# Shorter tail between attention and experts: last routing group sent from its own rows, last norm interleaved, weight split moved ahead of gating

A Trainium2 kernel in raw Bass, reviewed for correctness before it was run.

## The reference

~~~python
import numpy as np
import jax
import jax.numpy as jnp
def _softmax(x, axis=-1):
    return jax.nn.softmax(x, axis=axis)
def _gelu(x):
    return jax.nn.gelu(x, approximate=True)
def _silu(x):
    return jax.nn.silu(x)
def _sigmoid(x):
    return jax.nn.sigmoid(x)
def _layernorm(x, axis=-1, eps=1e-05):
    m = jnp.mean(x, axis=axis, keepdims=True)
    v = jnp.var(x, axis=axis, keepdims=True)
    return (x - m) / jnp.sqrt(v + eps)
def _scatter_add(tgt, idx, src, axis=0):
    return tgt.at[idx].add(src)
def _segment_sum(src, seg, n):
    return jax.ops.segment_sum(src, seg, n)
kernel_name = 'mk_seq_preln_d1_jaxref_r8_dd3721'
def setup_inputs(seed: int=0):
    np.random.seed(seed)
    _w = jnp.asarray
    def _L0_attn_setup():
        import jax, jax.numpy as jnp
        import numpy as np
        B, L, D_IN, D_OUT, H, WIN = (1, 256, 128, 128, 16, 64)
        D_H = D_OUT // H
        key = jax.random.key(seed)
        ks = jax.random.split(key, 5)
        s = 0.02
        return {'x': jax.random.normal(ks[0], (B, L, D_IN), dtype=jnp.float32), 'Wq': jax.random.normal(ks[1], (D_IN, D_OUT), dtype=jnp.float32) * s, 'Wk': jax.random.normal(ks[2], (D_IN, D_OUT), dtype=jnp.float32) * s, 'Wv': jax.random.normal(ks[3], (D_IN, D_OUT), dtype=jnp.float32) * s, 'Wo': jax.random.normal(ks[4], (D_OUT, D_IN), dtype=jnp.float32) * s}
    _L0_attn_in = _L0_attn_setup()
    def _L0_ffn_setup():
        import jax, jax.numpy as jnp
        import numpy as np
        TOP_K = 2
        CAPACITY_FACTOR = 1.0
        key = jax.random.key(seed)
        ks = jax.random.split(key, 4)
        sl, bs, hs, ffn, E = (256, 8, 128, 512, 8)
        x = jax.random.normal(ks[0], (sl, bs, hs), dtype=jnp.float32)
        w_router = jax.random.normal(ks[1], (hs, E), dtype=jnp.float32) * 0.02
        w1 = jax.random.normal(ks[2], (E, hs, ffn), dtype=jnp.float32) * 0.02
        w2 = jax.random.normal(ks[3], (E, ffn, hs), dtype=jnp.float32) * 0.02
        bias = jnp.zeros((1, 1, hs), dtype=jnp.float32)
        return {'x': x, 'w_router': w_router, 'w1': w1, 'w2': w2, 'bias': bias}
    _L0_ffn_in = _L0_ffn_setup()
    _d = {'L0_attn_x': _L0_attn_in['x'], 'L0_attn_Wq': _L0_attn_in['Wq'], 'L0_attn_Wk': _L0_attn_in['Wk'], 'L0_attn_Wv': _L0_attn_in['Wv'], 'L0_attn_Wo': _L0_attn_in['Wo'], 'L0_ffn_w_router': _L0_ffn_in['w_router'], 'L0_ffn_w1': _L0_ffn_in['w1'], 'L0_ffn_w2': _L0_ffn_in['w2'], 'L0_ffn_bias': _L0_ffn_in['bias']}
    _x0 = _d['L0_attn_x']
    _d['L0_attn_x'] = jax.random.normal(jax.random.fold_in(jax.random.key(seed), 1), (8, 1024, 128), dtype=_x0.dtype)
    del _x0
    return _d
def reference(L0_attn_x, L0_attn_Wq, L0_attn_Wk, L0_attn_Wv, L0_attn_Wo, L0_ffn_w_router, L0_ffn_w1, L0_ffn_w2, L0_ffn_bias):
    def _L0_attn_ref(x, Wq, Wk, Wv, Wo):
        import jax, jax.numpy as jnp
        import numpy as np
        B, L, D_IN, D_OUT, H, WIN = (1, 256, 128, 128, 16, 64)
        D_H = D_OUT // H
        Bx, Lx, _ = x.shape
        W = min(WIN, Lx)
        scale = D_H ** (-0.5)
        def split_heads(t):
            return t.reshape(Bx, Lx, H, D_H).transpose(0, 2, 1, 3)
        q = split_heads(x @ Wq)
        k = split_heads(x @ Wk)
        v = split_heads(x @ Wv)
        offsets = jnp.arange(W) - (W - 1)
        idx = jnp.arange(Lx)[:, None] + offsets[None, :]
        invalid = idx < 0
        idx = jnp.clip(idx, 0, Lx - 1)
        k_win = jnp.take(k, idx, axis=2)
        v_win = jnp.take(v, idx, axis=2)
        scores = jnp.einsum('bhld,bhlwd->bhlw', q, k_win) * scale
        scores = jnp.where(invalid[None, None, :, :], -jnp.inf, scores)
        attn = jax.nn.softmax(scores, axis=-1)
        ctx = jnp.einsum('bhlw,bhlwd->bhld', attn, v_win)
        ctx = ctx.transpose(0, 2, 1, 3).reshape(Bx, Lx, D_OUT)
        return ctx @ Wo
    def _L0_ffn_ref(x, w_router, w1, w2, bias):
        import jax, jax.numpy as jnp
        import numpy as np
        TOP_K = 2
        CAPACITY_FACTOR = 1.0
        sl, bs, hs = x.shape
        E = w_router.shape[1]
        xf = x.reshape(-1, hs)
        T = xf.shape[0]
        capacity = int(CAPACITY_FACTOR * TOP_K * T / E)
        scores = jax.nn.softmax(xf @ w_router, axis=-1)
        expert_weights, top_experts = jax.lax.top_k(scores, TOP_K)
        flat_e = top_experts.reshape(-1)
        flat_w = expert_weights.reshape(-1)
        N = flat_e.shape[0]
        order = jnp.argsort(flat_e, stable=True)
        bin_ids = flat_e[order]
        tpe = jnp.zeros((E,), jnp.int32).at[flat_e].add(1)
        starts = jnp.cumsum(tpe) - tpe
        offsets = jnp.arange(N) - starts[bin_ids]
        valid = offsets < capacity
        slot = jnp.where(valid, bin_ids * capacity + offsets, E * capacity)
        src = order // TOP_K
        xb = jnp.zeros((E * capacity + 1, hs), x.dtype).at[slot].set(xf[src])
        xb = xb[:-1].reshape(E, capacity, hs)
        h = jax.nn.gelu(jnp.einsum('ech,ehf->ecf', xb, w1))
        y = jnp.einsum('ecf,efh->ech', h, w2).reshape(E * capacity, hs)
        yv = jnp.where(valid[:, None], y[jnp.minimum(slot, E * capacity - 1)], 0.0)
        out = jnp.zeros((T, hs), x.dtype).at[src].add(flat_w[order][:, None] * yv)
        return out.reshape(sl, bs, hs) + bias
    x = L0_attn_x
    x = x + _L0_attn_ref(_layernorm(x, axis=-1), L0_attn_Wq, L0_attn_Wk, L0_attn_Wv, L0_attn_Wo)
    x = x + _L0_ffn_ref(_layernorm(x, axis=-1), L0_ffn_w_router, L0_ffn_w1, L0_ffn_w2, L0_ffn_bias)
    return x
_drawn_inputs = setup_inputs
def setup_inputs(seed=0):
    import zlib
    import numpy as np
    out = dict(_drawn_inputs(seed))
    spreads = {'L0_ffn_bias': (0.0, 0.1)}
    factors = {'L0_attn_Wq': 8.0,
     'L0_attn_Wk': 8.0,
     'L0_attn_Wv': 8.0,
     'L0_attn_Wo': 7.971,
     'L0_ffn_w_router': 5.303,
     'L0_ffn_w1': 4.756,
     'L0_ffn_w2': 4.689}
    for name, (base, spread) in spreads.items():
        noise = np.random.default_rng([zlib.crc32(name.encode()), seed]).standard_normal(out[name].shape)
        drawn = base * np.exp(spread * noise) if base else spread * noise
        out[name] = jnp.asarray(drawn.astype(out[name].dtype))
    for name, factor in factors.items():
        out[name] = (out[name] * factor).astype(out[name].dtype)
    return out
~~~

## The kernel before

This version passed the check below.

Parts that the change does not touch are left out, as marked.

~~~python
import concourse.bass as bass
from concourse import mybir
from contextlib import ExitStack
F32 = mybir.dt.float32
F32R = mybir.dt.float32r
BF16 = mybir.dt.bfloat16
I32 = mybir.dt.int32
U32 = mybir.dt.uint32
ALU = mybir.AluOpType
ACT = mybir.ActivationFunctionType
AX = mybir.AxisListType
BATCH, SEQ, D = 8, 1024, 128
H, DH, WIN = 16, 8, 64
E, TOPK, F = 8, 2, 512
T = BATCH * SEQ
CAP = TOPK * T // E
P = 128
NTILE = T // P
NPAIR = NTILE // 2
PAIRS_PER_SEQ = SEQ // (2 * P)
GROUP = SEQ // P
NGROUP = NTILE // GROUP
BLK = WIN
UNITS = 8
HP = H // 2
QUADS = 4
HQ = H // QUADS
VW = 2 * DH + 2
ROW = D + E + 1
SPP = CAP // P
LEAD = 3
FRONT = 4
NEG = -1.0e30
EPS = 1e-5
MAGIC = float(0x5F3759DF)
LOWEST = -104.0
FC = F // P
ROUTED_AT = PAIRS_PER_SEQ - 2
START = 2
CHUNKS = SPP // 4
ADDED = 16 * 4 * CHUNKS // 2
def moe_block_kernel(nc, x, wq, wk, wv, wo, w_router, w1, w2, bias, out):
    ctx = ExitStack()
    with ctx:
        def sb(name, shape, dt=F32):
            return ctx.enter_context(nc.sbuf_tensor(name, shape, dt))
        def sem(name):
            return ctx.enter_context(nc.semaphore(name))
        slots_dram = nc.dram_tensor("slots_dram", (E * CAP, ROW), F32, kind="Internal").ap()
# ... lines 50 to 96 left out
        r_cnt = sb("r_cnt", [P, E])
        send_rows = sb("send_rows", [P, GROUP, ROW])
        slot_id = sb("slot_id", [P, 2, GROUP], I32)
        w1_sb = sb("w1_sb", [P, 2, F])
        w2_sb = sb("w2_sb", [P, 2, FC, D])
        xg = sb("xg", [P, 2, SPP, ROW])
        w1_hl = sb("w1_hl", [P, 2, 2, F], F32R)
        xT_hl = sb("xT_hl", [P, 2, 2, 4 * P], F32R)
        y_sb = sb("y_sb", [P, 2, 4, D])
        with nc.sbuf_tensor("x_sb", [P, FRONT + NTILE + 2 * 3, D], F32) as x_sb:
            pass
        hT = sb("hT", [P, 2, FC, 4 * P])
        bank = [ctx.enter_context(nc.psum_tensor(f"bank{i}", [P, 512], F32)) for i in range(8)]
        scores = bank[0:4]
        pt_ps = bank[4]
        o_ps = bank[5:7]
        misc = bank[7]
        COUNTS = 256
        CTX_T, ATT = 0, 256
        def ctx_view(s):
            return o_ps[s][:, 0:2 * HP * VW].rearrange("p (j c) -> p j c", c=VW)
        ld_w = sem("ld_w")
        ld_x = [sem(f"ld_x{i}") for i in range(2)]
        c_pool = sem("c_pool")
        c_dve = sem("c_dve")
        dve_chain = sem("dve_chain")
        d_init = sem("d_init")
        s_xn = sem("s_xn")
        s_xn2 = sem("s_xn2")
        s_xnT = sem("s_xnT")
        s_xnT_sb = sem("s_xnT_sb")
# ... lines 128 to 144 left out
        s_x2 = sem("s_x2")
        s_xn2T = sem("s_xn2T")
        s_xn2T_sb = sem("s_xn2T_sb")
        s_lg = sem("s_lg")
# ... lines 149 to 186 left out
        def _(sp):
            xr = x.rearrange("b (s p) d -> p (b s) d", p=P)
            sp.dma_start(x_sb[:, FRONT:FRONT + 16, :], xr[:, 0:16, :]).then_inc(ld_x[0], 16)
            for src, dst in ((wq, wq_sb), (wk, wk_sb), (wv, wv_sb), (w_router, wr_sb)):
                sp.dma_start(dst[:, :], src).then_inc(ld_w, 16)
            wo4 = wo.rearrange("(j two d) n -> two j d n", two=2, d=DH)
            for two in range(2):
                for j in range(HP):
                    sp.dma_start(wo_sb[j * DH:(j + 1) * DH, two, :], wo4[two, j]).then_inc(ld_w, 16)
            sp.dma_start(bias_sb[:, :], bias.rearrange("a b d -> (a b) d").to_broadcast([P, D])).then_inc(ld_w, 16)
            sp.dma_start(x_sb[:, FRONT + 16:FRONT + NTILE, :], xr[:, 16:NTILE, :]).then_inc(ld_x[1], 16)
            sp.wait_ge(c_pool, 20)
            for e in range(E):
# ... lines 200 to 203 left out
            out_tiles = out[0:T, :].rearrange("(t p) d -> p t d", p=P)
            def keep_rows(n):
                sp.wait_ge(s_xn2, n + 1)
                sp.dma_start(rows_sb[:, bass.ds(2 * n, 2), 0:D], xn2[:, :, :]).then_inc(s_rows, 16)
            def stage(g, n):
                sp.wait_ge(s_rows, START + 16 * (n + 1))
                sp.sem_inc(s_turn_sp, 1)
                sp.wait_ge(s_slot, g + 1)
                sp.dma_start(send_rows[:, :, :],
                             rows_sb[:, bass.ds(FRONT + g * GROUP, GROUP), :]).then_inc(s_send, 16)
            def put_out(n):
                sp.wait_ge(s_xbias, n + 1)
                sp.dma_start(out_tiles[:, bass.ds(2 * n, 2), :],
                             xbias[:, bass.ds(n % 2, 1)].rearrange("p o s d -> p (o s) d")).then_inc(s_out, 16)
            def pair(n, g=None):
                put_out(n - 1)
                keep_rows(n)
                if g is not None:
                    stage(g, n)
            keep_rows(0)
            walk(sp, pair)
            put_out(NPAIR - 1)
            keep_rows(NPAIR)
            keep_rows(NPAIR + 1)
            stage(NGROUP - 1, NPAIR + 1)
            slots_e = slots_dram.rearrange("(e p j) w -> p e (j w)", e=E, p=P)
            w1_e = w1.rearrange("e h f -> h e f")
            w2_e = w2.rearrange("e (c p) h -> p e c h", p=P)
            def load_weights(e, r):
                sp.dma_start(w1_sb[:, r:r + 1, :], w1_e[:, bass.ds(e, 1), :]).then_inc(ld_e[r], 16)
                sp.dma_start(w2_sb[:, r:r + 1, :, :], w2_e[:, bass.ds(e, 1)]).then_inc(ld_e[r], 16)
            def load_slots(e, r):
                for c in range(CHUNKS):
                    sp.dma_start(xg[:, r:r + 1, 4 * c:4 * c + 4, :].rearrange("p o j w -> p o (j w)"),
                                 slots_e[:, bass.ds(e, 1), 4 * c * ROW:4 * (c + 1) * ROW]).then_inc(ld_g[r][c], 16)
            load_weights(0, 0)
            load_weights(1, 1)
            sp.wait_ge(s_out, START + 16 * NPAIR)
            sp.wait_ge(d_init, 16 * (E + 1))
            sp.wait_ge(s_scat, 16 * TOPK * NTILE)
            load_slots(0, 0)
            load_slots(1, 1)
# ... lines 246 to 255 left out
        def _(pool):
            pool.memset(ident[:, :], 0.0).then_inc(c_pool, 1)
            pool.memset(headmask[:, :], 1.0).then_inc(c_pool, 1)
            pool.memset(blocksel[:, :], 0.0).then_inc(c_pool, 1)
            pool.memset(window[:, :, :, :], 0.0).then_inc(c_pool, 1)
            pool.wait_ge(c_pool, 4)
            pool.affine_select(out=ident[:, :], in_=ident[:, :], compare_op=ALU.not_equal, fill=1.0, base=0,
                               pattern=[[-1, P]], channel_multiplier=1).then_inc(c_pool, 1)
            pool.affine_select(out=headmask[:, :], in_=headmask[:, :], compare_op=ALU.is_ge, fill=0.0, base=0,
# ... lines 265 to 280 left out
            def late_constants():
                pool.memset(empty_rows[:, :, :], 0.0).then_inc(c_pool, 1)
                pool.memset(before[:, :], 1.0).then_inc(c_pool, 1)
                pool.iota(rows_sb[:, FRONT:FRONT + NTILE, ROW - 1].bitcast(I32), pattern=[[P, NTILE]], base=0,
                          channel_multiplier=1).then_inc(c_pool, 1)
                pool.iota(erank[:, :], pattern=[[-1, E]], base=E, channel_multiplier=0,
                          allow_small_or_imprecise_dtypes=True).then_inc(c_pool, 1)
                pool.iota(eslot[:, :], pattern=[[CAP, E]], base=0, channel_multiplier=0,
                          allow_small_or_imprecise_dtypes=True).then_inc(c_pool, 1)
                pool.wait_ge(c_pool, 18)
                pool.iota(empty_rows[:, :, ROW - 1].bitcast(I32), pattern=[[1, SPP]], base=T,
                          channel_multiplier=SPP).then_inc(c_pool, 1)
                pool.affine_select(out=before[:, :], in_=before[:, :], compare_op=ALU.is_gt, fill=0.0, base=0,
                                   pattern=[[1, P]], channel_multiplier=-1).then_inc(c_pool, 1)
            def spread_queries(m, s):
                q = qT[:, bass.ds(m % 2, 1), s * P:(s + 1) * P].rearrange("p o (b q) -> p (o b) q", b=2)
                pool.tensor_tensor(out=qbd[s][:, :, :, :],
                                   in0=q.unsqueeze(2).to_broadcast([P, 2, HQ, BLK]),
                                   in1=quadmask[:, :].unsqueeze(1).unsqueeze(3).to_broadcast([P, 2, HQ, BLK]),
                                   op=ALU.mult).then_inc(s_qbd, 1)
            def send(tiles):
                for j in tiles:
                    for k in range(2):
                        pool.indirect_dma_start(
                            out=slots_dram,
                            out_offset=bass.IndirectOffsetOnAxis(ap=slot_id[:, k, j:j + 1].bitcast(U32), axis=0),
                            in_=send_rows[:, j, :],
                            in_offset=None, bounds_check=E * CAP - 1, oob_is_err=False).then_inc(s_scat, 16)
            def pair(n, g=None):
                pool.wait_ge(s_q_sb, n + 2)
                pool.wait_ge(s_scores, UNITS * n + 4)
                spread_queries(n + 1, 0)
                if g is not None:
                    pool.wait_ge(s_send, 16 * g + 16)
                    pool.sem_inc(s_turn_pool, 1)
                    send(range(GROUP // 2))
                pool.wait_ge(s_scores, UNITS * n + 8)
                spread_queries(n + 1, 1)
            def leave(n):
                pool.wait_ge(s_x2, START + 2 * n + 2)
                pool.wait_ge(s_out, START + 16 * n)
                pool.tensor_tensor(out=xbias[:, bass.ds(n % 2, 1)].rearrange("p o s d -> p (o s) d"),
                                   in0=x_sb[:, bass.ds(2 * n + FRONT, 2), :],
                                   in1=bias_sb[:, :].unsqueeze(1).to_broadcast([P, 2, D]),
                                   op=ALU.add).then_inc(s_xbias, 1)
            pool.wait_ge(c_dve, 2)
            pool.wait_ge(s_q_sb, 1)
            spread_queries(0, 0)
            spread_queries(0, 1)
            late_constants()
            pool.wait_ge(ld_w, 16 * 21)
            pair(0)
            with pool.Fori(1, PAIRS_PER_SEQ) as n:
                pair(n)
                leave(n - 1)
            pool.wait_ge(d_init, 16 * (E + 1))
            with pool.Fori(1, BATCH) as b:
                for i in range(PAIRS_PER_SEQ):
                    n = b * PAIRS_PER_SEQ + i
                    pair(n, b - 1 if i == ROUTED_AT + 1 else None)
                    leave(n - 1)
                send(range(GROUP // 2, GROUP))
                pool.wait_ge(s_scat, 16 * TOPK * GROUP * b)
                pool.sem_inc(s_sent, 1)
            leave(NPAIR - 1)
            pool.wait_ge(s_send, 16 * NGROUP)
            send(range(GROUP))
            def add_results(ee, r):
                for c in range(CHUNKS):
                    pool.wait_ge(f_y_sb, 2 + (2 * ee + r) * CHUNKS + c + 1)
                    pool.sem_inc(s_turn_pool, 1)
                    pool.wait_ge(d_init, 16 * (E + 1))
                    for k in range(4):
                        pool.indirect_dma_start(
                            out=out,
                            out_offset=bass.IndirectOffsetOnAxis(
                                ap=xg[:, r, 4 * c + k, ROW - 1:ROW].bitcast(U32), axis=0),
                            in_=y_sb[:, c % 2, k, :],
                            in_offset=None, bounds_check=T + CAP - 1, oob_is_err=True,
                            compute_op=ALU.add).then_inc(f_add[c % 2], 16)
                pool.wait_ge(f_add[0], ADDED * (2 * ee + r + 1))
                pool.sem_inc(s_turn_pool, 1)
                pool.wait_ge(f_add[1], ADDED * (2 * ee + r + 1))
                pool.sem_inc(f_added, 1)
            pool.wait_ge(s_out, START + 16 * NPAIR)
            with pool.Fori(0, E // 2) as ee:
                for r in range(2):
                    add_results(ee, r)
        @block.scalar
        def _(act):
            def query_key(m):
                act.wait_ge(s_qk, m + 1)
                nc.scalar.activation(qT[:, bass.ds(m % 2, 1), :].rearrange("p o q -> p (o q)"),
                                     misc[:, 0:2 * P], ACT.Copy, scale=float(DH) ** -0.5).then_inc(s_q_sb, 1)
                for g in range(QUADS // 2):
                    q = slice(32 * g, 32 * g + 32)
                    last = nc.scalar.activation(
                        kT[q, bass.ds(m % 2, 1), g, 0:4, :].rearrange("p o (b t) j -> p (o t) b j", t=2),
                        misc[q, 2 * P:4 * P].rearrange("p (t b j) -> p t b j", t=2, b=2), ACT.Copy)
                last.then_inc(s_k01_sb, 1)
            def query_key_next(n):
# ... lines 382 to 405 left out
            def context_T(n, s):
                act.wait_ge(s_ctxT, 2 * n + s + 1)
                nc.scalar.activation(ctxT[:, s, :, :, :],
                                     o_ps[s][0:HP * DH, CTX_T:CTX_T + 2 * P].rearrange(
                                         "p (b h q) -> p h b q", b=2, h=2), ACT.Copy).then_inc(s_ctxT_sb, 1)
            def router_T(n):
                act.wait_ge(s_xn2T, START + n + 1)
                nc.scalar.activation(xn2T[:, :], misc[:, 0:2 * P], ACT.Copy).then_inc(s_xn2T_sb, 1)
            def gate_exps(g):
                act.wait_ge(s_shift, g + 1)
                nc.scalar.activation(r_ex[:, :, :], r_sh[:, :, :], ACT.Exp).then_inc(s_rexp, 1)
            def pair(n, g=None, first=False):
                for k in range(UNITS):
                    if k + LEAD < UNITS:
# ... lines 420 to 437 left out
            for k in range(LEAD):
                exps(0, k)
            pair(0, first=True)
            walk(act, pair)
            context_T(NPAIR - 1, 1)
            router_T(NPAIR)
            router_T(NPAIR + 1)
            gate_exps(NGROUP - 1)
            def slots_hi(q, c):
                act.wait_ge(f_xT, q + 1)
                nc.scalar.activation(xT_hl[:, c % 2, 0, :], pt_ps[:, :], ACT.Copy).then_inc(f_xT_hi, 1)
            def experts(ee, last=False):
                for c in range(2 * CHUNKS):
                    q = ee * 2 * CHUNKS + c
                    for f in range(FC):
                        act.wait_ge(f_h, q * FC + f + 1)
                        nc.scalar.activation(hT[:, c % 2, f, :], bank[f][:, :], ACT.Gelu_apprx_tanh).then_inc(f_gelu, 1)
                    if not (last and c == 2 * CHUNKS - 1):
                        slots_hi(q + 1, c + 1)
            slots_hi(0, 0)
            with act.Fori(0, E // 2 - 1) as ee:
                experts(ee)
            experts(E // 2 - 1, last=True)
        @block.vector
        def _(dve):
            class Chain:
                def __init__(self, base):
                    self.base, self.steps = base, 0
                def mark(self, instruction):
                    instruction.then_inc(dve_chain, 1)
                    self.steps += 1
                def wait(self):
                    dve.wait_ge(dve_chain, self.base + self.steps)
            def norms(chain, first, second, steps):
                tiles = [x_sb[:, bass.ds(2 * a + FRONT + s, 1), :].rearrange("p o d -> p (o d)")
                         for a in (first, second) if a is not None for s in range(2)]
                w = len(tiles)
                v, y, a = veps[:, 0:w], rs_y[:, 0:w], rs_a[:, 0:w]
                mean, diff = meanvar[:, 0:w, 0], meanvar[:, 0:w, 1]
                for step in steps:
                    if step > 0:
                        chain.wait()
                    if step == 0:
                        for i, t in enumerate(tiles):
                            last = nc.vector.bn_stats(stats[:, i, :], t)
                        chain.mark(last)
# ... lines 484 to 488 left out
                    elif step == 2:
                        nc.vector.tensor_scalar(mean, mean, 0.5, None, ALU.mult)
                        nc.vector.tensor_scalar(v, v, 1.0 / D, EPS, ALU.mult, ALU.add)
                        chain.mark(nc.vector.scalar_tensor_tensor(out=diff, in0=diff, scalar=0.25, in1=diff,
# ... lines 493 to 495 left out
                    elif step == 4:
                        chain.mark(nc.vector.tensor_scalar(rs_i[:, 0:w], v.bitcast(I32), 1, None,
                                                           ALU.logical_shift_right))
                    elif step == 5:
                        chain.mark(nc.vector.tensor_scalar(y.bitcast(I32), rs_i[:, 0:w], -1.0, MAGIC, ALU.mult, ALU.add))
                    elif step < 15 and step % 3 == 0:
                        chain.mark(nc.vector.scalar_tensor_tensor(out=a, in0=y, scalar=-0.5, in1=y,
                                                                  op0=ALU.mult, op1=ALU.mult))
                    elif step < 15 and step % 3 == 1:
                        chain.mark(nc.vector.tensor_tensor(out=a, in0=a, in1=v, op=ALU.mult))
                    elif step < 15:
                        chain.mark(nc.vector.scalar_tensor_tensor(out=y, in0=a, scalar=1.5, in1=y,
                                                                  op0=ALU.add, op1=ALU.mult))
                    else:
                        i = 0
                        for which, dst, done in ((first, xn, s_xn), (second, xn2, s_xn2)):
                            if which is None:
                                continue
                            for s in range(2):
                                last = nc.vector.tensor_scalar(dst[:, s, :], tiles[i], meanvar[:, i, 0:1],
                                                               rs_y[:, i:i + 1], ALU.subtract, ALU.mult)
                                i += 1
                            last.then_inc(done, 1)
            ALL = range(16)
            def prep_T(m):
                dve.wait_ge(s_xnT, m + 1)
                nc.vector.tensor_copy(xnT[:, :], misc[:, 0:2 * P]).then_inc(s_xnT_sb, 1)
            def keys(m):
                dve.wait_ge(s_q_sb, m + 1)
                for g in range(QUADS // 2, QUADS):
                    q = slice(32 * g, 32 * g + 32)
                    last = nc.vector.tensor_copy(
                        kT[q, bass.ds(m % 2, 1), g, 0:4, :].rearrange("p o (b t) j -> p (o t) b j", t=2),
                        misc[q, 2 * P:4 * P].rearrange("p (t b j) -> p t b j", t=2, b=2))
                last.then_inc(s_k23_sb, 1)
            def score_max(n, k):
# ... lines 532 to 549 left out
            def residual(n, s):
                dve.wait_ge(s_att, 2 * n + s + 1)
                t = x_sb[:, bass.ds(2 * n + FRONT + s, 1), :].rearrange("p o d -> p (o d)")
                nc.vector.tensor_tensor(out=t, in0=o_ps[s][:, ATT:ATT + D], in1=t, op=ALU.add).then_inc(s_x2, 1)
            def logits(n):
                dve.wait_ge(s_lg, n + 1)
                nc.vector.tensor_copy(logits_sb[:, bass.ds(2 * n, 2), :].rearrange("p t e -> p (t e)"),
                                      misc[:, 0:2 * E]).then_inc(s_lg_sb, 1)
            def pick(chain, k, part):
                rank = erank[:, :].unsqueeze(1).to_broadcast([P, GROUP, E])
# ... lines 560 to 578 left out
            def shift(chain, g, part):
# ... lines 580 to 587 left out
                else:
                    chain.wait()
                    nc.vector.tensor_scalar(r_sh[:, :, :], r_sh[:, :, :], LOWEST, None, ALU.max).then_inc(s_shift, 1)
                    dve.wait_ge(s_shift, g + 1)
            def gates(chain, g, part):
# ... lines 593 to 605 left out
            def positions(chain, g, part):
# ... lines 607 to 630 left out
                else:
                    dve.wait_ge(s_sent, START + g)
                    for k in range(2):
                        last = nc.vector.tensor_reduce(slot_id[:, k, :], r_oh[:, k, :, :], AX.X, ALU.max)
                    last.then_inc(s_slot, 1)
            def route(chain, g, at):
                if at == 0:
# ... lines 638 to 663 left out
            for i, free in enumerate((s_x2, s_xn2T, s_lg_sb, s_pt_sb, s_rows, s_out, s_sent, f_added)):
                nc.vector.memset(scratch[:, i:i + 1], 0.0).then_inc(free, START)
            nc.vector.memset(scratch[:, 15:16], 0.0).then_inc(f_y_sb, 2)
            dve.wait_ge(c_dve, 1)
# ... lines 668 to 680 left out
            PRE = chain.steps
            PRE -= 1
            PER, ROUTE_STEPS = 15 + 2, 2 + 10 + 2 + 6
            def norm_step(chain, n, slot):
                if slot >= 8:
                    norms(chain, n + 3, n - 1, (slot - 8,))
                else:
                    norms(chain, n + 2, n - 2, (slot + 8,))
            def pair(n, g=None, first=False):
                chain = Chain(n * PER + PRE + ROUTE_STEPS * pair.routed + (1 if first else 0))
                for k in range(UNITS):
# ... lines 692 to 694 left out
                    if k == 4:
                        dve.wait_ge(s_x2, START + 2 * n)
                    norm_step(chain, n, 2 * k)
                    if k + LEAD < UNITS:
# ... lines 699 to 701 left out
                    if k == 3:
                        dve.wait_ge(s_xn2T, START + n)
                        dve.wait_ge(s_rows, START + 16 * n)
                        dve.wait_ge(s_xnT, n + 2)
                    norm_step(chain, n, 2 * k + 1)
                    if k == 0 and not first:
                        normalise(chain, n - 1, 1)
                    if k == 2:
                        keys(n + 1)
                    if k == 3 and not first:
                        residual(n - 1, 1)
                    if k == 5:
                        normalise(chain, n, 0)
                    if g is not None:
                        route(chain, g, k)
                    if k == 7:
                        logits(n)
                        residual(n, 0)
                assert chain.steps == (PER if not first else PER - 1) + (0 if g is None else ROUTE_STEPS)
            pair.routed = 0
            pair(0, first=True)
            pair(1)
            dve.wait_ge(ld_x[1], 16)
# ... lines 725 to 728 left out
                pair.routed = b - 1
                with dve.Fori(0, ROUTED_AT) as i:
                    pair(b * PAIRS_PER_SEQ + i)
                pair(b * PAIRS_PER_SEQ + ROUTED_AT, b - 1)
                pair.routed = b
                pair(b * PAIRS_PER_SEQ + ROUTED_AT + 1)
            chain = Chain(NPAIR * PER + PRE + ROUTE_STEPS * (BATCH - 1))
            normalise(chain, NPAIR - 1, 1)
            dve.wait_ge(s_xn2T, START + NPAIR)
            dve.wait_ge(s_rows, START + 16 * NPAIR)
            dve.wait_ge(s_xnT, NPAIR + 1)
            norms(chain, NPAIR + 2, NPAIR - 2, range(8, 16))
            logits(NPAIR)
            residual(NPAIR - 1, 1)
            dve.wait_ge(s_x2, START + 2 * NPAIR)
            dve.wait_ge(s_xn2T, START + NPAIR + 1)
            dve.wait_ge(s_rows, START + 16 * (NPAIR + 1))
            norms(chain, None, NPAIR - 1, ALL)
            logits(NPAIR + 1)
            dve.wait_ge(s_lg_sb, START + NPAIR + 2)
            for k in range(UNITS):
                route(chain, NGROUP - 1, k)
            def split_weights(e, r):
                dve.wait_ge(ld_e[r], 16 * (e - r) + 32)
                dve.sem_inc(s_turn_dve, 1)
                nc.vector.tensor_copy(w1_hl[:, r, 0, :], w1_sb[:, r, :]).then_inc(f_w, 1)
                dve.wait_ge(f_w, e + 1)
                nc.vector.tensor_tensor(out=w1_hl[:, r, 1, :], in0=w1_sb[:, r, :], in1=w1_hl[:, r, 0, :],
                                        op=ALU.subtract).then_inc(f_w_hl, 1)
            def slots_lo(q, c):
# ... lines 759 to 761 left out
            def gated(ee, q, c):
                r = c // CHUNKS
                dve.wait_ge(f_y, q + 1)
                if c < 2:
                    dve.wait_ge(f_added, START + 2 * ee)
                else:
                    dve.wait_ge(f_add[c % 2], 16 * 4 * (ee * CHUNKS + c // 2))
                gate = xg[:, r, (c % CHUNKS) * 4:(c % CHUNKS) * 4 + 4, bass.ds(D + 2 * ee + r, 1)]
                nc.vector.tensor_tensor(out=y_sb[:, c % 2, :, :],
                                        in0=o_ps[c % 2][:, :].rearrange("p (k d) -> p k d", k=4),
                                        in1=gate.to_broadcast([P, 4, D]), op=ALU.mult).then_inc(f_y_sb, 1)
            def experts(ee, last=False, first=False):
                for c in range(2 * CHUNKS):
                    q = ee * 2 * CHUNKS + c
                    if not (last and c == 2 * CHUNKS - 1):
                        slots_lo(q + 1, c + 1)
                    if c > 0:
                        gated(ee, q - 1, c - 1)
                    elif not first:
                        gated(ee - 1, q - 1, 2 * CHUNKS - 1)
                    if c == 1:
                        split_weights(2 * ee + 1, 1)
                    if c == 7 and not last:
                        split_weights(2 * ee + 2, 0)
                if last:
                    gated(ee, ee * 2 * CHUNKS + 2 * CHUNKS - 1, 2 * CHUNKS - 1)
            split_weights(0, 0)
            slots_lo(0, 0)
            experts(0, first=True)
            with dve.Fori(1, E // 2 - 1) as ee:
                experts(ee)
            experts(E // 2 - 1, last=True)
        @block.tensor
        def _(pe):
            mm = nc.tensor.matmul
            def prep_T(m):
                pe.wait_ge(s_xn, m + 1)
                for s in range(2):
                    last = nc.tensor.transpose(misc[:, s * P:(s + 1) * P], xn[:, s, :], ident[:, :])
                last.then_inc(s_xnT, 1)
            def query_key(m):
                pe.wait_ge(s_xnT_sb, m + 1)
                mm(misc[:, 0:2 * P], wq_sb[:, :], xnT[:, :], start=True, stop=True)
                mm(misc[:, 2 * P:4 * P], wk_sb[:, :], xnT[:, :], start=True, stop=True).then_inc(s_qk, 1)
            def values(m):
                pe.wait_ge(s_k01_sb, m + 1)
                pe.wait_ge(s_k23_sb, m + 1)
                for t in range(2):
                    last = mm(misc[:, t * P:(t + 1) * P], xnT[:, t * P:(t + 1) * P], wv_sb[:, :], start=True, stop=True)
                last.then_inc(s_v, 1)
            def score(m, k):
# ... lines 813 to 832 left out
            def probs_T(n, k):
                pe.wait_ge(s_exp, UNITS * n + k + 1)
                pe.wait_ge(s_pt_sb, START + UNITS * n + k)
                for c in range(4):
                    last = nc.tensor.transpose(pt_ps[:, c * P:(c + 1) * P], probs[:, k % 4, c, :], ident[:, :])
                last.then_inc(s_pt, 1)
            def weighted(n, k):
                s, blk, half = k // 4, (k // 2) % 2, k % 2
                pe.wait_ge(s_pt_sb, START + UNITS * n + k + 1)
                if k == 0:
                    pe.wait_ge(s_v_sb, n + 1)
                if k % 4 == 0:
                    pe.wait_ge(s_x2, START + 2 * n - 1 + s)
                for c in range(4):
                    j = 4 * half + c
# ... lines 848 to 850 left out
            def context_T(n, s):
                pe.wait_ge(s_ctx, 2 * n + s + 1)
                for blk in range(2):
                    last = nc.tensor.transpose(o_ps[s][:, CTX_T + blk * P:CTX_T + (blk + 1) * P],
                                               ctx_sb[:, s, blk * HP:(blk + 2) * HP, :].rearrange("p j d -> p (j d)"),
                                               ident[:, :])
                last.then_inc(s_ctxT, 1)
            def project(n, s):
                pe.wait_ge(s_ctxT_sb, 2 * n + s + 1)
                for par in range(2):
                    last = mm(o_ps[s][:, ATT:ATT + D], ctxT[:, s, par, :, :].rearrange("p b q -> p (b q)"),
                              wo_sb[:, par, :], start=(par == 0), stop=(par == 1))
                last.then_inc(s_att, 1)
            def router_T(n):
                pe.wait_ge(s_xn2, n + 1)
                for s in range(2):
                    last = nc.tensor.transpose(misc[:, s * P:(s + 1) * P], xn2[:, s, :], ident[:, :])
                last.then_inc(s_xn2T, 1)
            def router(n):
                for s in range(2):
                    last = mm(misc[:, s * E:(s + 1) * E], xn2T[:, s * P:(s + 1) * P], wr_sb[:, :], start=True, stop=True)
                last.then_inc(s_lg, 1)
            pe.wait_ge(c_pool, 5)
            prep_T(0)
            pe.wait_ge(ld_w, 16 * 21)
            query_key(0)
            values(0)
            pe.wait_ge(c_dve, 1)
            pe.wait_ge(c_pool, 13)
# ... lines 880 to 882 left out
            def counts(g):
                pe.wait_ge(s_sel, g + 1)
                sel = r_sel[:, :, :].rearrange("p t e -> p (t e)")
                W = (GROUP + 1) * E
                mm(misc[:, COUNTS:COUNTS + W], before[:, :], sel, start=True, stop=False)
                for back in range(1, GROUP + 1):
                    last = mm(misc[:, COUNTS + back * E:COUNTS + W], ones[:, :], sel[:, 0:W - back * E], start=False, stop=(back == GROUP))
                last.then_inc(s_pos, 1)
            def pair(n, g=None, first=False):
                for k in range(UNITS):
                    probs_T(n, k)
# ... lines 894 to 897 left out
                    if k > 0:
                        weighted(n, k - 1)
                    elif not first:
                        weighted(n - 1, UNITS - 1)
                    if k == 0:
                        pe.wait_ge(s_lg_sb, START + n)
                        prep_T(n + 1)
                    if k == 1:
                        if not first:
                            context_T(n - 1, 1)
                        query_key(n + 1)
                    if k == 2 and not first:
                        project(n - 1, 1)
                    if k == 3:
                        values(n + 1)
                    if k == 5:
                        pe.wait_ge(s_v_sb, n + 2)
                        router_T(n)
                    if k == 6:
                        context_T(n, 0)
                        pe.wait_ge(s_xn2T_sb, n + 1)
                        if g is not None:
                            counts(g)
                        router(n)
                    if k == 7:
                        project(n, 0)
            pair(0, first=True)
            pe.wait_ge(c_pool, 20)
            walk(pe, pair)
            weighted(NPAIR - 1, UNITS - 1)
            context_T(NPAIR - 1, 1)
            pe.wait_ge(s_lg_sb, START + NPAIR)
            router_T(NPAIR)
            project(NPAIR - 1, 1)
            pe.wait_ge(s_xn2T_sb, NPAIR + 1)
            router(NPAIR)
            pe.wait_ge(s_lg_sb, START + NPAIR + 1)
            router_T(NPAIR + 1)
            pe.wait_ge(s_xn2T_sb, NPAIR + 2)
            router(NPAIR + 1)
            pe.wait_ge(s_lg_sb, START + NPAIR + 2)
            counts(NGROUP - 1)
            PARTS = ((0, 0), (0, 1), (1, 0))
            def slots_T(ee, c):
                pe.wait_ge(ld_g[c // CHUNKS][c % CHUNKS], 16 * ee + 16)
                for k in range(4):
                    last = nc.tensor.transpose(pt_ps[:, k * P:(k + 1) * P],
                                               xg[:, c // CHUNKS, (c % CHUNKS) * 4 + k, 0:D], ident[:, :])
                last.then_inc(f_xT, 1)
            def hidden(ee, c, first):
                r, q = c // CHUNKS, ee * 2 * CHUNKS + c
                if c % CHUNKS == 0:
                    pe.wait_ge(f_w_hl, 2 * ee + r + 1)
                pe.wait_ge(f_xT_lo, q + 1)
                for f in range(FC):
                    if not (first and c == 0):
                        pe.wait_ge(f_gelu, (q - 1) * FC + f + 1)
                    for i, (a, b) in enumerate(PARTS):
# ... lines 956 to 958 left out
            def results(q, c):
# ... lines 960 to 966 left out
                last.then_inc(f_y, 1)
            def experts(ee, first=False, last=False):
                for c in range(2 * CHUNKS):
                    q = ee * 2 * CHUNKS + c
# ... lines 971 to 979 left out
                if last:
                    results(E * CHUNKS - 1, 2 * CHUNKS - 1)
            pe.wait_ge(s_x2, START + 2 * NPAIR)
            pe.wait_ge(s_max, UNITS * NPAIR + LEAD)
            slots_T(0, 0)
# ... lines 985 to 988 left out
_INS = ["L0_attn_x", "L0_attn_Wq", "L0_attn_Wk", "L0_attn_Wv", "L0_attn_Wo", "L0_ffn_w_router",
        "L0_ffn_w1", "L0_ffn_w2", "L0_ffn_bias"]
def kernel(**inputs):
# ... lines 992 to 997 left out
    for name in _INS:
        a = _np.ascontiguousarray(inputs[name])
        arrays[f"in_{name}"] = a
        args.append(nc.dram_tensor(f"in_{name}", a.shape, _mybir.dt.from_np(a.dtype), kind="ExternalInput").ap())
    out = nc.dram_tensor("out_0", (T + CAP, D), _mybir.dt.float32, kind="ExternalOutput").ap()
# ... lines 1003 to 1006 left out
~~~

## The change

The change shortens the serial stretch between the attention phase and the expert phase. The last pair's second layer norm is written straight into its place in `rows_sb`, and the last routing group is scattered from there, so two copies by DMA drop off the path. The tail's residual, norm and logits steps, and the matching transposes and projection on the tensor engine, are reordered so that the engines wait less for each other. In the expert loop the Vector engine splits the next expert's weights before it gates the previous chunk.

~~~diff
--- before.py
+++ after.py
@@ -110,8 +110,10 @@
         scores = bank[0:4]
         pt_ps = bank[4]
         o_ps = bank[5:7]
         misc = bank[7]
+        last_rows = rows_sb[:, FRONT + NTILE - GROUP:, :]
+        last_normed = rows_sb[:, FRONT + NTILE - 2:, 0:D]
         COUNTS = 256
         CTX_T, ATT = 0, 256
         def ctx_view(s):
             return o_ps[s][:, 0:2 * HP * VW].rearrange("p (j c) -> p j c", c=VW)
@@ -223,10 +225,8 @@
             keep_rows(0)
             walk(sp, pair)
             put_out(NPAIR - 1)
             keep_rows(NPAIR)
-            keep_rows(NPAIR + 1)
-            stage(NGROUP - 1, NPAIR + 1)
             slots_e = slots_dram.rearrange("(e p j) w -> p e (j w)", e=E, p=P)
             w1_e = w1.rearrange("e h f -> h e f")
             w2_e = w2.rearrange("e (c p) h -> p e c h", p=P)
             def load_weights(e, r):
@@ -297,24 +297,24 @@
                 pool.tensor_tensor(out=qbd[s][:, :, :, :],
                                    in0=q.unsqueeze(2).to_broadcast([P, 2, HQ, BLK]),
                                    in1=quadmask[:, :].unsqueeze(1).unsqueeze(3).to_broadcast([P, 2, HQ, BLK]),
                                    op=ALU.mult).then_inc(s_qbd, 1)
-            def send(tiles):
+            def send(rows, tiles):
                 for j in tiles:
                     for k in range(2):
                         pool.indirect_dma_start(
                             out=slots_dram,
                             out_offset=bass.IndirectOffsetOnAxis(ap=slot_id[:, k, j:j + 1].bitcast(U32), axis=0),
-                            in_=send_rows[:, j, :],
+                            in_=rows[:, j, :],
                             in_offset=None, bounds_check=E * CAP - 1, oob_is_err=False).then_inc(s_scat, 16)
             def pair(n, g=None):
                 pool.wait_ge(s_q_sb, n + 2)
                 pool.wait_ge(s_scores, UNITS * n + 4)
                 spread_queries(n + 1, 0)
                 if g is not None:
                     pool.wait_ge(s_send, 16 * g + 16)
                     pool.sem_inc(s_turn_pool, 1)
-                    send(range(GROUP // 2))
+                    send(send_rows, range(GROUP // 2))
                 pool.wait_ge(s_scores, UNITS * n + 8)
                 spread_queries(n + 1, 1)
             def leave(n):
                 pool.wait_ge(s_x2, START + 2 * n + 2)
@@ -338,14 +338,15 @@
                 for i in range(PAIRS_PER_SEQ):
                     n = b * PAIRS_PER_SEQ + i
                     pair(n, b - 1 if i == ROUTED_AT + 1 else None)
                     leave(n - 1)
-                send(range(GROUP // 2, GROUP))
+                send(send_rows, range(GROUP // 2, GROUP))
                 pool.wait_ge(s_scat, 16 * TOPK * GROUP * b)
                 pool.sem_inc(s_sent, 1)
             leave(NPAIR - 1)
-            pool.wait_ge(s_send, 16 * NGROUP)
-            send(range(GROUP))
+            pool.wait_ge(s_slot, NGROUP)
+            pool.wait_ge(s_rows, START + 16 * (NPAIR + 1))
+            send(last_rows, range(GROUP))
             def add_results(ee, r):
                 for c in range(CHUNKS):
                     pool.wait_ge(f_y_sb, 2 + (2 * ee + r) * CHUNKS + c + 1)
                     pool.sem_inc(s_turn_pool, 1)
@@ -467,9 +468,9 @@
                     instruction.then_inc(dve_chain, 1)
                     self.steps += 1
                 def wait(self):
                     dve.wait_ge(dve_chain, self.base + self.steps)
-            def norms(chain, first, second, steps):
+            def norms(chain, first, second, steps, normed=xn2):
                 tiles = [x_sb[:, bass.ds(2 * a + FRONT + s, 1), :].rearrange("p o d -> p (o d)")
                          for a in (first, second) if a is not None for s in range(2)]
                 w = len(tiles)
                 v, y, a = veps[:, 0:w], rs_y[:, 0:w], rs_a[:, 0:w]
@@ -507,9 +508,9 @@
                         chain.mark(nc.vector.scalar_tensor_tensor(out=y, in0=a, scalar=1.5, in1=y,
                                                                   op0=ALU.add, op1=ALU.mult))
                     else:
                         i = 0
-                        for which, dst, done in ((first, xn, s_xn), (second, xn2, s_xn2)):
+                        for which, dst, done in ((first, xn, s_xn), (second, normed, s_xn2)):
                             if which is None:
                                 continue
                             for s in range(2):
                                 last = nc.vector.tensor_scalar(dst[:, s, :], tiles[i], meanvar[:, i, 0:1],
@@ -737,14 +738,13 @@
             dve.wait_ge(s_xn2T, START + NPAIR)
             dve.wait_ge(s_rows, START + 16 * NPAIR)
             dve.wait_ge(s_xnT, NPAIR + 1)
             norms(chain, NPAIR + 2, NPAIR - 2, range(8, 16))
-            logits(NPAIR)
             residual(NPAIR - 1, 1)
             dve.wait_ge(s_x2, START + 2 * NPAIR)
-            dve.wait_ge(s_xn2T, START + NPAIR + 1)
-            dve.wait_ge(s_rows, START + 16 * (NPAIR + 1))
-            norms(chain, None, NPAIR - 1, ALL)
+            norms(chain, None, NPAIR - 1, range(8))
+            logits(NPAIR)
+            norms(chain, None, NPAIR - 1, range(8, 16), last_normed)
             logits(NPAIR + 1)
             dve.wait_ge(s_lg_sb, START + NPAIR + 2)
             for k in range(UNITS):
                 route(chain, NGROUP - 1, k)
@@ -774,16 +774,16 @@
                 for c in range(2 * CHUNKS):
                     q = ee * 2 * CHUNKS + c
                     if not (last and c == 2 * CHUNKS - 1):
                         slots_lo(q + 1, c + 1)
+                    if c == 1:
+                        split_weights(2 * ee + 1, 1)
+                    if c == 7 and not last:
+                        split_weights(2 * ee + 2, 0)
                     if c > 0:
                         gated(ee, q - 1, c - 1)
                     elif not first:
                         gated(ee - 1, q - 1, 2 * CHUNKS - 1)
-                    if c == 1:
-                        split_weights(2 * ee + 1, 1)
-                    if c == 7 and not last:
-                        split_weights(2 * ee + 2, 0)
                 if last:
                     gated(ee, ee * 2 * CHUNKS + 2 * CHUNKS - 1, 2 * CHUNKS - 1)
             split_weights(0, 0)
             slots_lo(0, 0)
@@ -860,12 +860,12 @@
                 for par in range(2):
                     last = mm(o_ps[s][:, ATT:ATT + D], ctxT[:, s, par, :, :].rearrange("p b q -> p (b q)"),
                               wo_sb[:, par, :], start=(par == 0), stop=(par == 1))
                 last.then_inc(s_att, 1)
-            def router_T(n):
+            def router_T(n, normed=xn2):
                 pe.wait_ge(s_xn2, n + 1)
                 for s in range(2):
-                    last = nc.tensor.transpose(misc[:, s * P:(s + 1) * P], xn2[:, s, :], ident[:, :])
+                    last = nc.tensor.transpose(misc[:, s * P:(s + 1) * P], normed[:, s, :], ident[:, :])
                 last.then_inc(s_xn2T, 1)
             def router(n):
                 for s in range(2):
                     last = mm(misc[:, s * E:(s + 1) * E], xn2T[:, s * P:(s + 1) * P], wr_sb[:, :], start=True, stop=True)
@@ -925,15 +925,15 @@
             pe.wait_ge(c_pool, 20)
             walk(pe, pair)
             weighted(NPAIR - 1, UNITS - 1)
             context_T(NPAIR - 1, 1)
+            project(NPAIR - 1, 1)
             pe.wait_ge(s_lg_sb, START + NPAIR)
             router_T(NPAIR)
-            project(NPAIR - 1, 1)
             pe.wait_ge(s_xn2T_sb, NPAIR + 1)
             router(NPAIR)
             pe.wait_ge(s_lg_sb, START + NPAIR + 1)
-            router_T(NPAIR + 1)
+            router_T(NPAIR + 1, last_normed)
             pe.wait_ge(s_xn2T_sb, NPAIR + 2)
             router(NPAIR + 1)
             pe.wait_ge(s_lg_sb, START + NPAIR + 2)
             counts(NGROUP - 1)
~~~

## The check

The check is the build for the chip, then a run in the instruction-level simulator with its race detector on. The run must end, and the outputs must be finite and agree with the reference within bounds. The ways it can end:

A. it passes
B. a data race: two accesses to the same memory (SBUF, PSUM or DRAM) that nothing orders, a PSUM bank conflict among them
C. a semaphore race: a wait that different increments can meet, or an increment or clear that is not ordered with a wait and can change what the wait sees
D. deadlock or hang: instructions wait on each other for ever, whether the build finds the cycle, the simulator stops, or the run times out
E. NaN or inf turns up in an output or on the way
F. wrong values: finite, but they differ from the reference by more than the check allows
G. a read of memory that was never written or still holds another tile's data, or an access out of bounds
H. the build refuses the kernel: no space, an operand or instruction that the hardware rules do not allow, or a check of the builder such as low-precision accumulation
I. the chip stops the program with an error

## The review, before the run

**Rows of the last group.** `keep_rows(n)` fills rows 2n and 2n+1 of `rows_sb`. The dropped `keep_rows(NPAIR + 1)` would have filled 66 and 67. `last_normed` starts at FRONT+NTILE-2 = 66, and `last_rows` covers 60 to 67, provided `rows_sb` has FRONT+NTILE = 68 rows. Its declaration is not shown, but 67 was the highest row ever written. No stage DMA still in flight touches these rows: stage 6 ends at row 59.

**Who fills `last_rows` before the Pool queue reads it.**
- Columns 0:D of rows 60–65 come from SP's DMAs. `pool.wait_ge(s_rows, START + 16 * (NPAIR + 1))` equals the total of the 33 remaining DMAs plus START, so no partial count can meet it.
- Rows 66–67 and the gate columns come from the Vector engine, ahead of `last.then_inc(s_slot, 1)`. Pool waits for `s_slot` = NGROUP = 8, the last increment. SP relied on the same semaphore for gates and slots before.
- Column ROW-1 comes from Pool's own iota. `pool.wait_ge(c_pool, 18)` in `late_constants` covers it: 13 earlier increments plus 5.
- `slot_id` is rewritten only after `dve.wait_ge(s_sent, START + g)` with g = 7, and seven trips supply START+7.

**Counts left over.** `s_send` ends at 16·7, and the largest remaining wait is 16·6+16. `s_scat` still gets 16·TOPK·NTILE. No shown line waits on `s_turn_sp`.

**Removed Vector waits.** The waits on `s_xn2T` and `s_rows` guarded the overwrite of `xn2`. The last norm no longer writes `xn2`, so SP's last copy and the transposes of `router_T(NPAIR)` may still be reading it. PE reads `last_normed` after `s_xn2` reaches NPAIR+2, signalled by the norm that wrote it.

**Norm scratch.** Steps 0–7 for NPAIR-1 reuse `stats`, `meanvar` and `rs_y` after step 15 of the previous norm. `residual(NPAIR - 1, 1)` and the wait on `s_x2` = START+2·NPAIR lie between, the same pattern as k = 3 to k = 4 in the loop. That wait also covers the fresh `x_sb` tiles. The split at step 8 begins with `chain.wait()`. The number of marks is unchanged, so later route waits keep their base.

**Deadlock in the tail.** Residual needs `s_att`. PE now projects before `router_T(NPAIR)`, needing only ACT's `context_T`, which needs the Vector `normalise` already issued. `s_lg_sb` = START+NPAIR comes from the last loop pair. SP's `put_out(NPAIR - 1)` needs that residual, which waits only for `keep_rows(NPAIR - 1)`, already issued. There is no cycle.

**PSUM.** `misc` is still passed on by `s_xn2T_sb` and `s_lg_sb`. The earlier projection writes `o_ps[1]` after ACT has read the transposed context, and the residual reads it after `s_att`.

**Weight split moved up (least trusted).** At c = 1, `w1_hl[:, 1]` is overwritten for expert 2ee+1. The last PE read is hidden chunk 8ee-1. The gating at c = 0 waited `f_y` ≥ 8ee, so that chunk is finished; with ee = 0 there is no earlier reader. At c = 7, `w1_hl[:, 0]` was last read in chunk 8ee+3, and the gating at c = 6 waited `f_y` ≥ 8ee+6.

The split now stalls on `ld_e[r]` before the next gating. The SP refill loop is hidden, but the buffers it needs are free once experts 2ee-1 (c = 1) and 2ee (c = 7) are done, and their last gatings come earlier. Only a needlessly late SP wait would close a cycle. `f_w` still sees experts in order.

**Build, shapes, numerics.** `normed[:, s, :]` is [P, 128] and contiguous, and `rows[:, j, :]` is [P, ROW] as before. Offsets are multiples of 4 bytes. PE and the scatter get the same values as before. The early `load_weights` calls write buffers with no earlier shown use.

Chances: A 88%, B 4%, C 1%, D 3%, E 0.5%, F 1%, G 0.5%, H 1.5%, I 0.5%.
Forecast: A.

## The result

The version passed the check.

## Which parts matter

Each of these was run through the same check:

- the change without its part at lines 471 to 746 (from `def norms(chain, first, second, steps):`) of the kernel before: produced NaN or inf ("NonfiniteError: bank7 has 32768 nan elements, 100%")

## Why

**One hand-over, three engines.** The old tail wrote the last norm into `xn2`. SP then ran `keep_rows(NPAIR + 1)` to copy it to rows 66 and 67 of `rows_sb`, and PE transposed `xn2`. The new tail drops that copy, lets the Vector engine write `last_normed`, and lets PE read `last_normed`. The rows agree: `FRONT + NTILE - 2` is 66, and `bass.ds(2 * n, 2)` with n = 33 gives 66 and 67.

The partial run bears this out. Without the Vector part, the last norm goes to `xn2` again. The SP copy is still gone, and PE still transposes `last_normed`, so nothing in the shown code writes columns 0:D of rows 66 and 67. The result was "NonfiniteError: bank7 has 32768 nan elements, 100%". Bank 7 is `misc`, and 32768 is 128 × 256, the size of `misc[:, 0:2 * P]`, which the two transposes fill and ACT's `router_T` reads. PE's wait on `s_xn2` was met all the same, because the semaphore counts a norm and does not say where it was written.

**From the norm to the scatter.** `last.then_inc(done, 1)` raises `s_xn2`, for which PE's `router_T(NPAIR + 1, last_normed)` waits. Its transposes lead through `s_xn2T`, `s_xn2T_sb` and `s_lg` to `logits(NPAIR + 1)`. `dve.wait_ge(s_lg_sb, START + NPAIR + 2)` then precedes the last `route`, which raises `s_slot`. Pool's `pool.wait_ge(s_slot, NGROUP)` asks for 8, one increment per group, so columns 0:D of rows 66 and 67 are written before the scatter.

**Rows 64 and 65.** These still come from SP's `keep_rows(NPAIR)`, and the chain above does not cover that copy. The wait on `s_rows` does: START + 16·33 = 530 is the whole total of 33 copies, numbers 0 to 32. Without that wait the scatter could read rows 64 and 65 while SP's copy is in flight (not run).

**Dropped waits.** `dve.wait_ge(s_rows, START + 16 * (NPAIR + 1))` kept the last norm from overwriting `xn2` while SP read it. The last norm no longer writes `xn2`, so that reason is gone. To drop the wait and keep `xn2` as the target would have raced with the copy (not run).

**Split norm.** Steps 0 to 7 run before `logits(NPAIR)` and steps 8 to 15 after it. Each step above 0 begins with `chain.wait()`, so step 8 still waits for step 7. The marks keep their number.

**Tail order on PE.** `project(NPAIR - 1, 1)` needs `s_ctxT_sb`. ACT raises it in `context_T(NPAIR - 1, 1)`, before its own `router_T(NPAIR)`. PE's new order matches ACT's, and `residual(NPAIR - 1, 1)` on the Vector engine no longer sits behind `logits(NPAIR)`.

**Weight split.** CHUNKS is 4. At c = 1, `w1_hl[:, 1]` was last read in chunk 8ee−1, and the gating at c = 0 waited for `f_y` ≥ 8ee; with ee = 0 there is neither that gating nor an earlier reader. At c = 7, slot 0 was last read in chunk 8ee+3, and the gating at c = 6 waited for `f_y` ≥ 8ee+6. Moving the split one gating earlier therefore stays behind the last reader.

**Not settled.** No run isolates the tail order on PE or the moved weight split. SP's refill loop is among the lines left out, so the pass itself is what shows that the earlier wait on `ld_e[r]` closes no cycle. No timing is shown, so the gain is open.

## On a chip

The pass leaves open whether the shorter tail is faster on a chip; nothing shown measures it. Pool's new wait on `s_rows` does not depend on how copies overlap, because it asks for the full total; that rests on the code and on the Trainium skill's page "DMA: Bandwidth & Descriptors", which says that only the full count tells that all data has landed.

## The review in hindsight

The forecast was right. The deciding step was to lay out rows 60 to 67 by writer: SP's copies for 60 to 65, the Vector engine for 66 and 67 and the gate columns, Pool's iota for the last column, and a full-total wait for each foreign writer. The partial run shows that PE's new read depends on the Vector part: take that part away and `misc` fills with NaN. It does not test the scatter's waits.

One step was right but could have been fuller. For the scatter of rows 66 and 67 the review says that they come "from the Vector engine, ahead of `last.then_inc(s_slot, 1)`". That is issue order on one engine, with Pool's wait on `s_slot` behind it. A chain of semaphores was in the shown code too: `s_xn2` to PE, `s_xn2T` to ACT, `s_xn2T_sb` back to PE, `s_lg` to `logits(NPAIR + 1)`, and only then the route that raises `s_slot`.

The review gave the moved weight split the least trust and left the SP refill open with "Only a needlessly late SP wait would close a cycle." The lines that would close that point are not printed, so naming it as open was fair.

## What to carry to other kernels

When a change sends a result straight to its final place and drops a copy, list the producer, the removed copy and every reader, and check that all name the same rows. A semaphore wait does not catch a mismatch: in the partial run the norm's semaphore was met while the columns that the transposes read had never been written. When a scatter reads a buffer filled by several engines, give each writer its own ordering, and for DMAs that share a semaphore and may be in flight together wait for the total that includes all of them, since a smaller count can be met by parts of different DMAs.
